# A change to a kernel

A Trainium2 kernel in raw Bass. Each change is traced through the code before it is run; then its result is given, and at the end why.

## The inputs

From the reference program:

~~~python
kernel_name = 'mk_adj_preln_d2_adj_r2_e70964'
_drawn_inputs = setup_inputs
def setup_inputs(seed: int=0):
    np.random.seed(seed)
    _w = jnp.asarray
    def _rec_inputs():
        import jax
        import jax.numpy as jnp
        _gk = jax.random.key(seed)
        x = -0.0005207 + 1.001 * jax.random.normal(jax.random.fold_in(_gk, 1), (4096, 128), jnp.float32)
        _a = jax.random.bernoulli(jax.random.fold_in(_gk, 2), 0.00195312, (4096, 4096))
        _a = jnp.logical_or(_a, jnp.swapaxes(_a, -1, -2))
        _a = jnp.logical_or(_a, jnp.eye(4096, dtype=bool))
        _af = _a.astype(jnp.float32)
        _af = _af * jax.random.uniform(jax.random.fold_in(_gk, 3), (4096, 4096), jnp.float32, 0.05, 2.05)
        adj = _af
        return (x, adj)
    x, adj = _rec_inputs()
    def _L0_gnn_setup():
        import jax, jax.numpy as jnp
        import numpy as np
        N = 4096
        D = 128
        CUTOFF = 1.0
        MU = 1.0
        SIGMA = 0.5
        def sensitivity(r, mu, sigma):
            return jnp.exp(-(1.0 / r - 1.0 / mu) ** 2 / (2.0 * sigma * sigma))
        key = jax.random.key(seed)
        k_z, k_d, k_w = jax.random.split(key, 3)
        z = jax.random.normal(k_z, (N, D), dtype=jnp.float32)
        dist_matrix = jax.random.uniform(k_d, (N, N), dtype=jnp.float32) * 2.0 + 0.05
        W = jax.random.normal(k_w, (D, D), dtype=jnp.float32)
        B = jnp.zeros((D,), dtype=jnp.float32)
        return {'z': z, 'dist_matrix': dist_matrix, 'W': W, 'B': B}
    _L0_gnn_all = _L0_gnn_setup()
    _L0_gnn_in = {k: v for k, v in _L0_gnn_all.items() if k in ('W', 'B')}
    del _L0_gnn_all
    def _L1_gnn_setup():
        import jax, jax.numpy as jnp
        import numpy as np
        N = 4096
        D_IN = 128
        D_OUT = 128
        key = jax.random.key(seed)
        k1, k2, k3 = jax.random.split(key, 3)
        x = jax.random.normal(k1, (N, D_IN), dtype=jnp.float32)
        adj = jax.random.uniform(k2, (N, N), dtype=jnp.float32)
        W = jax.random.normal(k3, (D_OUT, D_IN), dtype=jnp.float32) * (1.0 / np.sqrt(D_IN))
        return {'x': x, 'adj': adj, 'W': W}
    _L1_gnn_all = _L1_gnn_setup()
    _L1_gnn_in = {k: v for k, v in _L1_gnn_all.items() if k in ('W',)}
    del _L1_gnn_all
    return {'x': x, 'adj': adj, 'L0_gnn_W': _L0_gnn_in['W'], 'L0_gnn_B': _L0_gnn_in['B'], 'L1_gnn_W': _L1_gnn_in['W']}
def setup_inputs(seed=0):
    import zlib
    import numpy as np
    out = dict(_drawn_inputs(seed))
    spreads = {'L0_gnn_B': (0.0, 0.435)}
    factors = {}
    for name, (base, spread) in spreads.items():
        noise = np.random.default_rng([zlib.crc32(name.encode()), seed]).standard_normal(out[name].shape)
        drawn = base * np.exp(spread * noise) if base else spread * noise
        out[name] = jnp.asarray(drawn.astype(out[name].dtype))
    for name, factor in factors.items():
        out[name] = (out[name] * factor).astype(out[name].dtype)
    return out
~~~

## The kernel

This version passes the check below.

~~~python
from contextlib import ExitStack
import concourse.bass as bass
from concourse import mybir
P = 128
F32 = mybir.dt.float32
ALU = mybir.AluOpType
ACT = mybir.ActivationFunctionType
AX_X = mybir.AxisListType.X
EPS = 1e-5
CUTOFF = 1.0
LN_GUARD = 2.0 ** -30
G = 8
C4 = 4
Q = 4
B = 32
T = 4
RAW, KEPT, WTS, LATE = 3, 4, 5, 3
LAG = 2
PAIRS = G * C4
UNITS = 2 * PAIRS
ORDER = [[0, 1, 2, 3, 4, 5, 6, 7]]
for turn_row in range(1, G):
    young = turn_row - 1
    ORDER.append([c for c in range(G) if c // 2 != young // 2] + [young ^ 1, young])
def col(u):
    return ORDER[u // G][u % G]
def at_once(u):
    return col(u) < u // G
def spills(u):
    return col(u) >= u // G and (u // G, col(u)) != (G - 1, G - 1)
def spill_count(u):
    return sum(spills(v) for v in range(u % KEPT, u + 1, KEPT))
def once_count(u):
    return sum(at_once(v) for v in range(u + 1))
JOBS = {15: [(0, 0)], 22: [(0, 1)], 23: [(1, 1)],
        30: [(0, 2)], 31: [(1, 2)], 33: [(2, 2)],
        38: [(0, 3)], 39: [(1, 3)], 41: [(2, 3)], 43: [(3, 3)],
        46: [(0, 4)], 47: [(1, 4)], 49: [(2, 4)], 51: [(3, 4)], 53: [(4, 4)],
        55: [(1, 5)], 57: [(2, 5)], 59: [(3, 5)], 61: [(4, 5)], 63: [(5, 5)]}
TAIL = [(2, 6), (3, 6), (4, 6), (5, 6), (6, 6), (0, 5), (0, 6), (1, 6),
        (2, 7), (3, 7), (4, 7), (5, 7), (6, 7), (7, 7), (0, 7), (1, 7)]
IN_TURN = [job for u in sorted(JOBS) for job in JOBS[u]]
LOADED = IN_TURN + [job for job in TAIL if job != (G - 1, G - 1)]
ENDS = [r for r, c in TAIL if c == G - 1]
PE_SUMS = 3
def squared_by_dve(u):
    return u < PE_SUMS * G and u % (4 if u < G else 2) == (3 if u < G else 1)
EARLY_TURNS = 5
STEPS = {"own_rows": (2, 3), "copy_x1t": (1, 2), "turn_x1": (2, 3), "make_x1": (3, 4), "copy_hid": (3, 4),
         "turn_hid": (4, 5), "multiply_support": (5, 6), "make_support": (5, 7), "sum_quads": (1, 1)}
def step_at(g, idx, name):
    return g >= 1 and idx == STEPS[name][g >= EARLY_TURNS]
def dve_squares(u):
    return sum(squared_by_dve(v) for v in range(u + 1))
def act_squares(u):
    return sum(not squared_by_dve(v) for v in range(u + 1))
def first_job(u):
    return sum(len(JOBS[v]) for v in JOBS if v < u)
def late_slot(j):
    if j < len(IN_TURN):
        return j % LATE
    tail = [(len(IN_TURN) + i) % LATE for i in range(LATE)] + [LATE + i for i in range(2 * RAW)]
    return tail[(j - len(IN_TURN)) % len(tail)]
def slot_before(j):
    return max((i for i in range(j) if late_slot(i) == late_slot(j)), default=None)
def slot_count(j):
    return sum(late_slot(i) == late_slot(j) for i in range(j + 1))
def build(nc, x, adj, w0, b0, w1, out):
    N, D = x.shape
    NT = N // P
    ROWS = N // G
    W = N // (C4 * Q)
    ctx = ExitStack()
    with ctx:
        def sb(name, shape):
            return ctx.enter_context(nc.sbuf_tensor(name, shape, F32))
        def ps(name, shape):
            return ctx.enter_context(nc.psum_tensor(name, shape, F32))
        def sem(name):
            return ctx.enter_context(nc.semaphore(name))
        spill = nc.dram_tensor("adj_t_spill", [G, G, P, T * ROWS], F32, kind="Internal").ap()
        ident = sb("ident", [P, P])
        thirty_second = sb("thirty_second", [P, 1])
        quad_sum = sb("quad_sum", [P, Q, B])
        own_quad = sb("own_quad", [P, T, Q, C4])
        ones = sb("ones", [P, B])
        w0_sb = sb("w0_sb", [D, D])
        w1t = sb("w1t", [D, D])
        b_all = sb("b_all", [P, D])
        x1 = sb("x1", [P, NT, D])
        msg = sb("msg", [P, NT, D])
        support = sb("support", [P, NT, D])
        mixed = sb("mixed", [D, 2, ROWS])
        raw = sb("raw", [P, RAW, 16, W])
        kept = sb("kept", [P, KEPT, T, ROWS])
        late = sb("late", [P, LATE, T, ROWS])
        wt = sb("wt", [P, WTS, T, ROWS])
        x1t = sb("x1t", [D, ROWS])
        hid = sb("hid", [P, T, D])
        hid_t = sb("hid_t", [D, ROWS])
        bn = sb("bn", [P, 8, 6])
        mv = sb("mv", [P, NT, 2])
        var0 = sb("var0", [P, NT])
        rs0 = sb("rs0", [P, NT])
        tmp0 = sb("tmp0", [P, 8])
        bn1 = sb("bn1", [P, T, 6])
        mv1 = sb("mv1", [P, T, 2])
        rowpart = sb("rowpart", [P, 2, T, Q, C4])
        rowown = sb("rowown", [P, T, Q, C4])
        pows = sb("pows", [P, 2, T])
        inv = sb("inv", [P, 2, T])
        tmp1 = sb("tmp1", [P, 2, T])
        scale = sb("scale", [P, T])
        dinv = sb("dinv", [P, NT])
        ones_row = late[0:1, 0, 0, 0:P]
        b_row = late[0:1, 0, 0, P:P + D]
        w1_sb = late[:, 0, 1, 0:D]
        END_SLOT = (UNITS - 4) % KEPT
        mix_end = [kept[:, END_SLOT, i, :] for i in range(2)]
        fin = [kept[:, END_SLOT, 2 + i, :].rearrange("p (a d) -> p a d", a=T) for i in range(2)]
        acc0 = ps("acc0", [D, ROWS])
        side = ps("side", [P, ROWS])
        mix = [ps(f"mix{i}", [D, ROWS]) for i in range(6)]
        once_bank = mix + mix[0:2]
        tail_bank = [acc0, side] + mix[2:] + mix[0:2]
        turn_bank = [mix[2], mix[3]]
        msg_bank = [mix[4], mix[5]]
        sum_bank = [mix[0], mix[3], mix[4]]
        x_loaded = [sem(f"x_loaded{i}") for i in range(C4)]
        w_loaded = sem("w_loaded")
        raw_loaded = [sem(f"raw_loaded{i}") for i in range(RAW)]
        spilled = [sem(f"spilled{i}") for i in range(KEPT)]
        late_loaded = [sem(f"late_loaded{i}") for i in range(LATE + 2 * RAW)]
        out_written = [sem(f"out_written{i}") for i in range(2)]
        ident_zeroed = sem("ident_zeroed")
        ident_done = sem("ident_done")
        ones_done = sem("ones_done")
        quads_done = sem("quads_done")
        small_mm = sem("small_mm")
        small_copied = sem("small_copied")
        bn_done = sem("bn_done")
        mv_done = sem("mv_done")
        var_done = sem("var_done")
        rs_ln = sem("rs_ln")
        rs_exp = sem("rs_exp")
        rs_newton = sem("rs_newton")
        h0_done = sem("h0_done")
        h0_turned = sem("h0_turned")
        h0_t_done = sem("h0_t_done")
        m_multiplied = sem("m_multiplied")
        msg_done = sem("msg_done")
        turned = sem("turned")
        summed = sem("summed")
        cut_done = sem("cut_done")
        ln_done = sem("ln_done")
        inv_done = sem("inv_done")
        square_done = sem("square_done")
        quad_done = sem("quad_done")
        tiles_summed = sem("tiles_summed")
        sums_copied = sem("sums_copied")
        wt_done = sem("wt_done")
        acc0_done = sem("acc0_done")
        once_done = sem("once_done")
        late_done = sem("late_done")
        evicted = sem("evicted")
        quads_summed = sem("quads_summed")
        rows_owned = sem("rows_owned")
        rows_summed = sem("rows_summed")
        x1t_copied = sem("x1t_copied")
        x1_turned = sem("x1_turned")
        x1_done = sem("x1_done")
        stats_done = sem("stats_done")
        moments_done = sem("moments_done")
        hid_done = sem("hid_done")
        pows_done = sem("pows_done")
        pows_ln = sem("pows_ln")
        pows_exp = sem("pows_exp")
        newton = sem("newton")
        scale_done = sem("scale_done")
        hid_turned = sem("hid_turned")
        hid_t_done = sem("hid_t_done")
        sup_multiplied = sem("sup_multiplied")
        sup_done = sem("sup_done")
        mix_copied = sem("mix_copied")
        mix_added = sem("mix_added")
        mix_turned = sem("mix_turned")
        out_summed = sem("out_summed")
        out_relu = sem("out_relu")
        out_done = sem("out_done")
        adj_parts = adj.rearrange("(R e h i) (C q w) -> R h C q i e w", e=16, h=2, i=B, C=C4, q=Q)
        x_parts = x.rearrange("(C q k h i) d -> C h q i k d", C=C4, q=Q, k=T, h=2, i=B)
        out_parts = out.rearrange("(C q k h i) d -> C h q i k d", C=C4, q=Q, k=T, h=2, i=B)
        def late_tile(slot):
            if slot < LATE:
                return late[:, slot]
            half = (slot - LATE) % 2
            return raw[:, (slot - LATE) // 2, half * 8:half * 8 + 8].rearrange("p e w -> p (e w)").rearrange(
                "p (k i) -> p k i", k=T)
        def by_tile(t):
            return t.rearrange("d (q k i) -> d k q i", q=Q, k=T)
        def in_tiles(t):
            return t.rearrange("d (k q i) -> d k q i", k=T, q=Q)
        block = ctx.enter_context(nc.Block())
        @block.sync
        def _(sp):
            def load(n):
                g = n // C4
                if n >= RAW:
                    if n - RAW >= PE_SUMS * C4:
                        sp.wait_ge(summed, n - RAW + 1 - PE_SUMS * C4)
                    sp.wait_ge(turned, 2 * (n - RAW + 1))
                for e in range(0, 16, 4):
                    for q in (0, 2, 1, 3):
                        sp.dma_start(raw[q * B:(q + 1) * B, n % RAW, e:e + 4],
                                     adj_parts[g // 2, g % 2, col(2 * n) // 2, q, :, e:e + 4]
                                     ).then_inc(raw_loaded[n % RAW], 16)
            def load_x(c):
                for h in range(2):
                    for q in range(Q):
                        sp.dma_start(x1[q * B:(q + 1) * B, c * 8 + h * T:c * 8 + h * T + T],
                                     x_parts[c, h, q]).then_inc(x_loaded[c], 16)
            def store(u):
                sp.dma_start(spill[u // G, col(u)],
                             kept[:, u % KEPT].rearrange("p k i -> p (k i)")).then_inc(spilled[u % KEPT], 16)
            sp.dma_start(w0_sb[:], w0).then_inc(w_loaded, 16)
            sp.dma_start(w1_sb, w1).then_inc(w_loaded, 16)
            sp.dma_start(b_row, b0.rearrange("(a d) -> a d", a=1)).then_inc(w_loaded, 16)
            load_x(0)
            load(0)
            load_x(1)
            load(1)
            load_x(2)
            load_x(3)
            load(2)
            for u in range(UNITS):
                if spills(u):
                    sp.wait_ge(turned, u + 1)
                    store(u)
                if u % 2 == 1 and u // 2 + RAW < PAIRS:
                    load(u // 2 + RAW)
            for i, r in enumerate(ENDS):
                sp.wait_ge(out_done, i + 1)
                for q in range(Q):
                    sp.dma_start(out_parts[r // 2, r % 2, q],
                                 fin[i % 2][q * B:(q + 1) * B]).then_inc(out_written[i % 2], 16)
            for i in range(2):
                sp.wait_ge(out_written[i], 64 * (G // 2))
        @block.gpsimd
        def _(pool):
            nc.gpsimd.memset(ident[:], 0.0).then_inc(ident_zeroed, 1)
            nc.gpsimd.memset(ones_row, 1.0)
            nc.gpsimd.memset(ones[:], 1.0)
            nc.gpsimd.memset(thirty_second[:], 1.0 / B).then_inc(ones_done, 1)
            pool.wait_ge(ident_zeroed, 1)
            nc.gpsimd.affine_select(out=ident[:], in_=ident[:], compare_op=ALU.not_equal, fill=1.0, base=0,
                                    pattern=[[-1, P]], channel_multiplier=1).then_inc(ident_done, 1)
            for c in range(1, C4):
                pool.wait_ge(mv_done, c + 1)
                for a in range(c * 8, c * 8 + 8):
                    last = nc.gpsimd.tensor_scalar(support[:, a, :], x1[:, a, :], mv[:, a, 0:1], 0.0,
                                                   ALU.subtract, ALU.max)
                last.then_inc(h0_done, 1)
            for j, (r, c) in enumerate(LOADED):
                slot = late_slot(j)
                u = r * G + ORDER[r].index(c)
                before = slot_before(j)
                if before is not None:
                    pool.wait_ge(late_done, before + 1)
                elif slot >= LATE:
                    last_pair = max(n for n in range(PAIRS) if n % RAW == (slot - LATE) // 2)
                    pool.wait_ge(summed, last_pair + 1 - PE_SUMS * C4)
                    pool.wait_ge(turned, 2 * last_pair + 2)
                pool.wait_ge(spilled[u % KEPT], 16 * spill_count(u))
                pool.dma_start(late_tile(slot).rearrange("p k i -> p (k i)"),
                               spill[r, c]).then_inc(late_loaded[slot], 16)
        @block.tensor
        def _(pe):
            def turn_h0(c):
                pe.wait_ge(h0_done, c + 1)
                if c >= 1:
                    pe.wait_ge(h0_t_done, c)
                for a in range(8):
                    last = nc.tensor.transpose(turn_bank[a // 4][:, (a % 4) * P:(a % 4 + 1) * P],
                                               support[:, c * 8 + a, :], ident[:])
                last.then_inc(h0_turned, 1)
            def multiply_msg(c):
                pe.wait_ge(h0_t_done, c + 1)
                if c >= 1:
                    pe.wait_ge(msg_done, c)
                for a in range(8):
                    src = (hid_t, x1t)[a // 4]
                    last = nc.tensor.matmul(msg_bank[a // 4][:, (a % 4) * P:(a % 4 + 1) * P],
                                            src[:, (a % 4) * P:(a % 4 + 1) * P], w0_sb[:], start=True, stop=True)
                last.then_inc(m_multiplied, 1)
            def multiply_weights(u):
                first, last = u % G == 0, u % G == G - 1
                pe.wait_ge(wt_done, u + 1)
                if u < G and u % 2 == 0:
                    pe.wait_ge(msg_done, u // 2 + 1)
                if first and u >= G:
                    pe.wait_ge(x1t_copied, u // G)
                for k in range(T):
                    mm = nc.tensor.matmul(acc0[:], msg[:, col(u) * T + k, :], wt[:, u % WTS, k, :],
                                          start=(first and k == 0), stop=(last and k == T - 1))
                mm.then_inc(acc0_done, 1)
            def mix_once(u):
                g, c = u // G, col(u)
                pe.wait_ge(turned, u + 1)
                if c == g - 1:
                    pe.wait_ge(sup_done, g)
                first = [v for v in range(g * G, g * G + G) if at_once(v)][0] == u
                if first and g >= 6:
                    pe.wait_ge(evicted, g - 5)
                for k in range(T):
                    mm = nc.tensor.matmul(once_bank[g][:], support[:, c * T + k, :], kept[:, u % KEPT, k, :],
                                          start=(first and k == 0), stop=False)
                mm.then_inc(once_done, 1)
            def mix_late(j, bank, start, stop):
                r, c = LOADED[j]
                slot = late_slot(j)
                pe.wait_ge(late_loaded[slot], 16 * slot_count(j))
                pe.wait_ge(sup_done, c + 1)
                for k in range(T):
                    mm = nc.tensor.matmul(bank[:], support[:, c * T + k, :], late_tile(slot)[:, k, :],
                                          start=(start and k == 0), stop=(stop and k == T - 1))
                mm.then_inc(late_done, 1)
            def sum_tiles(u):
                pe.wait_ge(turned, u + 1)
                bank = sum_bank[u // G]
                for k in range(T):
                    mm = nc.tensor.matmul(bank[k * B:(k + 1) * B, :], ones[:], kept[:, u % KEPT, k, :],
                                          start=(u % G == 0), stop=(u % G == G - 1))
                mm.then_inc(tiles_summed, 1)
            def turn_sums(g):
                pe.wait_ge(sums_copied, g + 1)
                for a in range(T):
                    mm = nc.tensor.matmul(side[:, a:a + 1], hid_t[:, a * P:(a + 1) * P], thirty_second[:],
                                          start=True, stop=True)
                mm.then_inc(quads_summed, 1)
            def sum_quads(g):
                pe.wait_ge(summed, C4 * (g + 1 - PE_SUMS))
                if g == PE_SUMS:
                    pe.wait_ge(quads_done, 2)
                nc.tensor.matmul(side[:, 0:T * Q * C4], quad_sum[:].rearrange("p q i -> p (q i)"),
                                 rowpart[:, g % 2].rearrange("p a q c -> p (a q c)"),
                                 start=True, stop=True).then_inc(quads_summed, 1)
            def turn_x1(g):
                pe.wait_ge(x1t_copied, g + 1)
                pe.wait_ge(rows_owned, g + 1)
                for a in range(T):
                    last = nc.tensor.transpose(side[:, a * P:(a + 1) * P], x1t[:, a * P:(a + 1) * P], ident[:])
                last.then_inc(x1_turned, 1)
            def turn_hid(g):
                pe.wait_ge(hid_done, g + 1)
                for a in range(T):
                    last = nc.tensor.transpose(side[:, a * P:(a + 1) * P], hid[:, a, :], ident[:])
                last.then_inc(hid_turned, 1)
            def multiply_support(g):
                pe.wait_ge(hid_t_done, g + 1)
                for a in range(T):
                    mm = nc.tensor.matmul(side[:, a * P:(a + 1) * P], hid_t[:, a * P:(a + 1) * P], w1t[:],
                                          start=True, stop=True)
                mm.then_inc(sup_multiplied, 1)
            pe.wait_ge(ident_done, 1)
            pe.wait_ge(ones_done, 1)
            pe.wait_ge(w_loaded, 48)
            nc.tensor.matmul(side[:, 0:D], ones_row, b_row, start=True, stop=True)
            nc.tensor.transpose(side[:, D:2 * D], w1_sb, ident[:]).then_inc(small_mm, 1)
            pe.wait_ge(small_copied, 1)
            for u in range(UNITS):
                g, idx = u // G, u % G
                if g == 0 and idx % 2 == 0:
                    turn_h0(idx // 2)
                    multiply_msg(idx // 2)
                if g > PE_SUMS and step_at(g, idx, "sum_quads"):
                    sum_quads(g - 1)
                if step_at(g, idx, "turn_hid"):
                    turn_hid(g - 1)
                if step_at(g, idx, "multiply_support"):
                    multiply_support(g - 1)
                if g < PE_SUMS:
                    sum_tiles(u)
                if at_once(u) and idx < G - 1 and not (g >= 6 and idx == 0):
                    mix_once(u)
                if 1 <= g <= PE_SUMS and step_at(g, idx, "sum_quads"):
                    turn_sums(g - 1)
                if step_at(g, idx, "turn_x1"):
                    turn_x1(g - 1)
                if u >= LAG:
                    multiply_weights(u - LAG)
                for i, (r, c) in enumerate(JOBS.get(u, [])):
                    mix_late(first_job(u) + i, mix[r], r == 0 and c == 0, (r, c) in ((0, 4), (1, 5)))
                if g >= 6 and idx == 0:
                    mix_once(u)
                if g >= 1 and idx == G - 1:
                    mix_once(u)
            def turn_out(i):
                r = ENDS[i]
                if r >= 2:
                    pe.wait_ge(mix_copied, i + 1)
                else:
                    pe.wait_ge(mix_added, i - 5)
                for a in range(T):
                    last = nc.tensor.transpose(tail_bank[r][:, a * P:(a + 1) * P], mix_end[i % 2][:, a * P:(a + 1) * P],
                                               ident[:])
                last.then_inc(mix_turned, 1)
            ended = 0
            loads = len(IN_TURN)
            for t, (r, c) in enumerate(TAIL):
                if t == 0:
                    sum_quads(G - 1)
                if t < LAG:
                    multiply_weights(UNITS - LAG + t)
                if t == 3:
                    turn_x1(G - 1)
                if t == 5:
                    turn_hid(G - 1)
                if t == 6:
                    multiply_support(G - 1)
                if (r, c) == (1, 6):
                    pe.wait_ge(sup_done, G)
                if (r, c) == (G - 1, G - 1):
                    for k in range(T):
                        mm = nc.tensor.matmul(tail_bank[r][:], support[:, c * T + k, :],
                                              kept[:, (UNITS - 2) % KEPT, k, :], start=False, stop=(k == T - 1))
                    mm.then_inc(late_done, 1)
                else:
                    mix_late(loads, tail_bank[r], (r, c) in ((0, 5), (1, 6)), c == G - 1)
                    loads += 1
                if c == G - 1:
                    ended += 1
                    if ended >= 2:
                        turn_out(ended - 2)
            turn_out(G - 1)
        @block.scalar
        def _(act):
            def log(u):
                v = wt[:, u % WTS]
                act.wait_ge(cut_done, u + 1)
                nc.scalar.activation(v, v, ACT.Ln, bias=LN_GUARD).then_inc(ln_done, 1)
            def invert(u):
                v = wt[:, u % WTS]
                act.wait_ge(ln_done, u + 1)
                nc.scalar.activation(v, v, ACT.Exp, scale=-1.0).then_inc(inv_done, 1)
            def square(u):
                v = wt[:, u % WTS]
                act.wait_ge(inv_done, u + 1)
                nc.scalar.activation(v, v, ACT.Square, bias=-1.0).then_inc(square_done, 1)
            def weigh(u):
                v = wt[:, u % WTS]
                if squared_by_dve(u):
                    act.wait_ge(quad_done, dve_squares(u))
                    nc.scalar.activation(v, v, ACT.Exp, scale=-2.0, bias=-2.0).then_inc(wt_done, 1)
                else:
                    act.wait_ge(square_done, act_squares(u))
                    nc.scalar.activation(v, v, ACT.Exp, scale=-2.0).then_inc(wt_done, 1)
            def copy_sums(g):
                act.wait_ge(tiles_summed, G * (g + 1))
                if g == 0:
                    act.wait_ge(m_multiplied, C4)
                else:
                    act.wait_ge(sup_multiplied, g)
                nc.scalar.copy(in_tiles(hid_t[:]), by_tile(sum_bank[g][:])).then_inc(sums_copied, 1)
            def std_rows(c):
                v = slice(c * 8, c * 8 + 8)
                act.wait_ge(var_done, c + 1)
                nc.scalar.activation(rs0[:, v], var0[:, v], ACT.Ln).then_inc(rs_ln, 1)
                act.wait_ge(rs_ln, c + 1)
                nc.scalar.activation(rs0[:, v], rs0[:, v], ACT.Exp, scale=-0.5).then_inc(rs_exp, 1)
            def copy_h0(c):
                act.wait_ge(h0_turned, c + 1)
                if c >= 1:
                    act.wait_ge(m_multiplied, c)
                nc.scalar.copy(hid_t[:], turn_bank[0][:])
                nc.scalar.copy(x1t[:], turn_bank[1][:]).then_inc(h0_t_done, 1)
            def copy_x1t(g):
                act.wait_ge(acc0_done, (g + 1) * G)
                nc.scalar.copy(in_tiles(x1t[:]), by_tile(acc0[:])).then_inc(x1t_copied, 1)
            def log_pows(g):
                act.wait_ge(pows_done, g + 1)
                nc.scalar.activation(inv[:], pows[:], ACT.Ln).then_inc(pows_ln, 1)
            def exp_pows(g):
                act.wait_ge(pows_ln, g + 1)
                nc.scalar.activation(inv[:], inv[:], ACT.Exp, scale=-0.5).then_inc(pows_exp, 1)
            def copy_hid(g):
                act.wait_ge(hid_turned, g + 1)
                nc.scalar.copy(hid_t[:], side[:]).then_inc(hid_t_done, 1)
            def evict(r):
                act.wait_ge(late_done, IN_TURN.index((r, r + 4)) + 1)
                nc.scalar.copy(mixed[:, r], mix[r][:]).then_inc(evicted, 1)
            nc.scalar.preload_act_table_set("natural_log_exp_and_others")
            act.wait_ge(small_mm, 1)
            nc.scalar.copy(w1t[:], side[:, D:2 * D])
            nc.scalar.copy(b_all[:], side[:, 0:D]).then_inc(small_copied, 1)
            std_rows(0)
            copy_h0(0)
            for u in range(UNITS):
                g, idx = u // G, u % G
                log(u)
                if u >= 1 and not squared_by_dve(u - 1):
                    square(u - 1)
                invert(u)
                if step_at(g, idx, "copy_x1t"):
                    copy_x1t(g - 1)
                if u >= 1:
                    weigh(u - 1)
                if g == 0 and idx in (1, 3, 5):
                    std_rows((idx + 1) // 2)
                    copy_h0((idx + 1) // 2)
                if 1 <= g <= PE_SUMS and idx == 0:
                    copy_sums(g - 1)
                if g >= 6 and idx == 0:
                    evict(g - 6)
                if step_at(g, idx, "copy_hid"):
                    log_pows(g - 1)
                    copy_hid(g - 1)
                    exp_pows(g - 1)
            square(UNITS - 1)
            weigh(UNITS - 1)
            copy_x1t(G - 1)
            log_pows(G - 1)
            copy_hid(G - 1)
            exp_pows(G - 1)
            for i, r in enumerate(ENDS):
                if r >= 2:
                    if i == 0:
                        act.wait_ge(once_done, once_count(UNITS - 1))
                    act.wait_ge(late_done, len(IN_TURN) + TAIL.index((r, G - 1)) + 1)
                    if i >= 2:
                        act.wait_ge(mix_turned, i - 1)
                    nc.scalar.copy(in_tiles(mix_end[i % 2]), by_tile(tail_bank[r][:])).then_inc(mix_copied, 1)
        @block.vector
        def _(dve):
            def turn(u):
                n, h = u // 2, col(u) % 2
                if u % 2 == 0:
                    dve.wait_ge(raw_loaded[n % RAW], 256 * (n // RAW + 1))
                if u >= KEPT:
                    v = u - KEPT
                    if spills(v):
                        dve.wait_ge(spilled[v % KEPT], 16 * spill_count(v))
                    if at_once(v):
                        dve.wait_ge(once_done, once_count(v))
                dst = kept[:, u % KEPT].rearrange("p k (e i) -> p e k i", i=B)
                src = raw[:, n % RAW].rearrange("p e (k h i) -> p e k h i", k=T, h=2)[:, :, :, h, :]
                nc.vector.transpose(dst, src).then_inc(turned, 1)
            def row_sum(n):
                g, jp = n // C4, n % C4
                if g >= PE_SUMS + 2 and jp == 0:
                    dve.wait_ge(quads_summed, g - 1)
                dst = rowpart[:, g % 2, :, :, jp].rearrange("p a q -> p q a")
                src = raw[:, n % RAW].rearrange("p (q a) w -> p q a w", q=Q)
                nc.vector.tensor_reduce(dst, src, AX_X, ALU.add).then_inc(summed, 1)
            def cut(u):
                v = kept[:, u % KEPT]
                dve.wait_ge(turned, u + 1)
                if u >= WTS:
                    dve.wait_ge(acc0_done, u - WTS + 1)
                nc.vector.scalar_tensor_tensor(out=wt[:, u % WTS], in0=v, scalar=CUTOFF, in1=v, op0=ALU.is_lt,
                                               op1=ALU.mult).then_inc(cut_done, 1)
            def quad(u):
                v = wt[:, u % WTS]
                dve.wait_ge(inv_done, u + 1)
                nc.vector.scalar_tensor_tensor(out=v, in0=v, scalar=-2.0, in1=v, op0=ALU.add,
                                               op1=ALU.mult).then_inc(quad_done, 1)
            def newton_step(y, a, tmp, done, before):
                nc.vector.tensor_tensor(tmp, y, y, ALU.mult).then_inc(done, 1)
                dve.wait_ge(done, before + 1)
                nc.vector.scalar_tensor_tensor(out=tmp, in0=tmp, scalar=-0.5, in1=a, op0=ALU.mult,
                                               op1=ALU.mult).then_inc(done, 1)
                dve.wait_ge(done, before + 2)
                nc.vector.scalar_tensor_tensor(out=y, in0=tmp, scalar=1.5, in1=y, op0=ALU.add,
                                               op1=ALU.mult).then_inc(done, 1)
            def take_moments(c):
                dve.wait_ge(x_loaded[c], 128)
                for a in range(8):
                    last = nc.vector.bn_stats(bn[:, a, :], x1[:, c * 8 + a, :])
                last.then_inc(bn_done, 1)
                dve.wait_ge(bn_done, c + 1)
                for a in range(8):
                    last = nc.vector.bn_aggr(mv[:, c * 8 + a, :], bn[:, a, :])
                last.then_inc(mv_done, 1)
                dve.wait_ge(mv_done, c + 1)
                nc.vector.tensor_scalar(var0[:, c * 8:c * 8 + 8], mv[:, c * 8:c * 8 + 8, 1], EPS, None,
                                        ALU.add).then_inc(var_done, 1)
                if c == 0:
                    for a in range(8):
                        last = nc.vector.tensor_scalar(support[:, a, :], x1[:, a, :], mv[:, a, 0:1], 0.0,
                                                       ALU.subtract, ALU.max)
                    last.then_inc(h0_done, 1)
            def invert_std(c):
                dve.wait_ge(rs_exp, c + 1)
                newton_step(rs0[:, c * 8:c * 8 + 8], var0[:, c * 8:c * 8 + 8], tmp0[:], rs_newton, 3 * c)
            def make_msg(c):
                dve.wait_ge(m_multiplied, c + 1)
                dve.wait_ge(rs_newton, 3 * c + 3)
                if c == 0:
                    dve.wait_ge(small_copied, 1)
                for a in range(8):
                    n = c * 8 + a
                    last = nc.vector.scalar_tensor_tensor(out=msg[:, n, :],
                                                          in0=msg_bank[a // 4][:, (a % 4) * P:(a % 4 + 1) * P],
                                                          scalar=rs0[:, n:n + 1], in1=b_all[:], op0=ALU.mult,
                                                          op1=ALU.add)
                last.then_inc(msg_done, 1)
            def make_quads():
                dve.wait_ge(ident_done, 1)
                quads = ident[:].rearrange("p (q i) -> p q i", q=Q)
                for q in range(Q):
                    nc.vector.tensor_reduce(quad_sum[:, q], ident[:].rearrange("p (q i) -> p i q", q=Q), AX_X, ALU.add)
                for a in range(T):
                    for c in range(C4):
                        last = nc.vector.tensor_reduce(own_quad[:, a, :, c:c + 1], quads, AX_X, ALU.add)
                last.then_inc(quads_done, 2)
            def own_rows(g):
                dve.wait_ge(quads_summed, g + 1)
                if g >= 1:
                    dve.wait_ge(newton, 3 * g)
                if g < PE_SUMS:
                    nc.vector.tensor_copy(pows[:, 0, :], side[:, 0:T]).then_inc(rows_owned, 1)
                    dve.wait_ge(rows_owned, g + 1)
                    return
                if g == PE_SUMS:
                    dve.wait_ge(quads_done, 2)
                nc.vector.tensor_tensor(rowown[:], side[:, 0:T * Q * C4].rearrange("p (a q c) -> p a q c", a=T, q=Q),
                                        own_quad[:], ALU.mult).then_inc(rows_owned, 1)
                dve.wait_ge(rows_owned, g + 1)
                nc.vector.tensor_reduce(pows[:, 0, :], rowown[:].rearrange("p a q c -> p a (q c)"), AX_X,
                                        ALU.add).then_inc(rows_summed, 1)
            def make_x1(g):
                rows = x1[:, g * T:(g + 1) * T, :]
                dve.wait_ge(x1_turned, g + 1)
                nc.vector.tensor_tensor(rows, side[:].rearrange("p (a d) -> p a d", a=T), rows,
                                        ALU.add).then_inc(x1_done, 1)
                dve.wait_ge(x1_done, g + 1)
                for a in range(T):
                    last = nc.vector.bn_stats(bn1[:, a, :], x1[:, g * T + a, :])
                last.then_inc(stats_done, 1)
                dve.wait_ge(stats_done, g + 1)
                for a in range(T):
                    last = nc.vector.bn_aggr(mv1[:, a, :], bn1[:, a, :])
                last.then_inc(moments_done, 1)
                dve.wait_ge(moments_done, g + 1)
                for a in range(T):
                    last = nc.vector.tensor_scalar(hid[:, a, :], x1[:, g * T + a, :], mv1[:, a, 0:1], 0.0,
                                                   ALU.subtract, ALU.max)
                last.then_inc(hid_done, 1)
                if g >= PE_SUMS:
                    dve.wait_ge(rows_summed, g + 1 - PE_SUMS)
                nc.vector.tensor_scalar(pows[:, 0, :], pows[:, 0, :], 1.0, None, ALU.add)
                nc.vector.tensor_scalar(pows[:, 1, :], mv1[:, :, 1], EPS, None, ALU.add).then_inc(pows_done, 1)
            def make_support(g):
                dve.wait_ge(pows_exp, g + 1)
                newton_step(inv[:], pows[:], tmp1[:], newton, g * 3)
                dve.wait_ge(newton, g * 3 + 3)
                nc.vector.tensor_copy(dinv[:, g * T:(g + 1) * T], inv[:, 0, :])
                nc.vector.tensor_tensor(scale[:], inv[:, 0, :], inv[:, 1, :], ALU.mult).then_inc(scale_done, 1)
                dve.wait_ge(scale_done, g + 1)
                dve.wait_ge(sup_multiplied, g + 1)
                for a in range(T):
                    last = nc.vector.tensor_scalar(support[:, g * T + a, :], side[:, a * P:(a + 1) * P],
                                                   scale[:, a:a + 1], None, ALU.mult)
                last.then_inc(sup_done, 1)
            take_moments(0)
            make_quads()
            for u in range(UNITS):
                g, idx = u // G, u % G
                turn(u)
                if g < PE_SUMS:
                    cut(u)
                    if u >= 1 and squared_by_dve(u - 1):
                        quad(u - 1)
                elif u >= 1 and squared_by_dve(u - 1):
                    quad(u - 1)
                if idx % 2 == 1 and g >= PE_SUMS:
                    row_sum(u // 2)
                if g == 0 and idx % 2 == 0:
                    invert_std(idx // 2)
                    if idx < 6:
                        take_moments(idx // 2 + 1)
                elif g == 0:
                    make_msg(idx // 2)
                if g >= PE_SUMS:
                    cut(u)
                if step_at(g, idx, "own_rows"):
                    own_rows(g - 1)
                if step_at(g, idx, "make_x1"):
                    make_x1(g - 1)
                if step_at(g, idx, "make_support"):
                    make_support(g - 1)
            own_rows(G - 1)
            make_x1(G - 1)
            make_support(G - 1)
            def finish(i):
                r = ENDS[i]
                rows = slice(r * T, r * T + T)
                dve.wait_ge(mix_turned, i + 1)
                if i >= 2:
                    dve.wait_ge(out_written[i % 2], 64 * (i // 2))
                nc.vector.tensor_tensor(fin[i % 2], tail_bank[r][:].rearrange("p (a d) -> p a d", a=T),
                                        support[:, rows, :], ALU.add).then_inc(out_summed, 1)
                dve.wait_ge(out_summed, i + 1)
                for a in range(T):
                    last = nc.vector.tensor_scalar(fin[i % 2][:, a, :], fin[i % 2][:, a, :],
                                                   dinv[:, r * T + a:r * T + a + 1], 0.0, ALU.mult, ALU.max)
                last.then_inc(out_relu, 1)
                dve.wait_ge(out_relu, i + 1)
                nc.vector.tensor_tensor(fin[i % 2], fin[i % 2], x1[:, rows, :], ALU.add).then_inc(out_done, 1)
            def add_mixed(i):
                r = ENDS[i]
                dve.wait_ge(late_done, len(IN_TURN) + TAIL.index((r, G - 1)) + 1)
                dve.wait_ge(mix_turned, i - 1)
                dve.wait_ge(evicted, 2)
                nc.vector.tensor_tensor(in_tiles(mix_end[i % 2]), by_tile(tail_bank[r][:]), by_tile(mixed[:, r]),
                                        ALU.add).then_inc(mix_added, 1)
            for i, r in enumerate(ENDS):
                if r < 2:
                    add_mixed(i)
                if i >= 1:
                    finish(i - 1)
            finish(G - 1)
_INS = ["x", "adj", "L0_gnn_W", "L0_gnn_B", "L1_gnn_W"]
def kernel(**inputs):
    import numpy as _np
    import concourse.bacc as _bacc
    from concourse import mybir as _mybir
    from concourse.bass_utils import run_bass_kernel_spmd as _run
    nc = _bacc.Bacc("TRN2", target_bir_lowering=False, num_devices=1)
    arrays, args = {}, []
    for name in _INS:
        a = _np.ascontiguousarray(inputs[name])
        arrays[f"in_{name}_dram"] = a
        args.append(nc.dram_tensor(f"in_{name}_dram", a.shape, _mybir.dt.from_np(a.dtype), kind="ExternalInput").ap())
    shape = inputs["x"].shape
    args.append(nc.dram_tensor("out_0_dram", shape, _mybir.dt.float32, kind="ExternalOutput").ap())
    build(nc, *args)
    r = _run(nc, [arrays], core_ids=[0])
    return r.results[0]["out_0_dram"]
~~~

## The check

Each version is built for the chip and then run in the instruction-level simulator with its race detector on. The run must end, and the outputs must be finite and agree with the reference within bounds. A version can fail by a data race, a semaphore race, a deadlock, NaN or inf, wrong values, a read of memory that it has not written, or a refusal by the build. The simulator fills memory that was never written with NaN and refuses most reads of bytes that still belong to an earlier tile.

## Change 1, to the kernel above

~~~diff
--- before.py
+++ after.py
@@ -14,7 +14,7 @@
 Q = 4
 B = 32
 T = 4
-RAW, KEPT, WTS, LATE = 3, 4, 5, 3
+RAW, KEPT, WTS, LATE = 3, 4, 6, 2
 LAG = 2
 PAIRS = G * C4
 UNITS = 2 * PAIRS
@@ -50,10 +50,28 @@
          "turn_hid": (4, 5), "multiply_support": (5, 6), "make_support": (5, 7), "sum_quads": (1, 1)}
 def step_at(g, idx, name):
     return g >= 1 and idx == STEPS[name][g >= EARLY_TURNS]
+POOL_TURNS = (1, 2, 3, 4)
+POOL_IDX = 2
+POOL_DELAY = 3
+def inverted_by_pool(u):
+    return u // G in POOL_TURNS and u % G == POOL_IDX
+def weigh_order():
+    order = []
+    for u in range(UNITS):
+        if not inverted_by_pool(u):
+            order.append(u)
+        if u + 1 >= POOL_DELAY and inverted_by_pool(u + 1 - POOL_DELAY):
+            order.append(u + 1 - POOL_DELAY)
+    return order
+WEIGHED = weigh_order()
+def act_inverts(u):
+    return sum(not inverted_by_pool(v) for v in range(u + 1))
+def pool_inverts(u):
+    return sum(inverted_by_pool(v) for v in range(u + 1))
+def square_count(u):
+    return sum(not squared_by_dve(v) for v in WEIGHED[:WEIGHED.index(u) + 1])
 def dve_squares(u):
     return sum(squared_by_dve(v) for v in range(u + 1))
-def act_squares(u):
-    return sum(not squared_by_dve(v) for v in range(u + 1))
 def first_job(u):
     return sum(len(JOBS[v]) for v in JOBS if v < u)
 def late_slot(j):
@@ -63,6 +81,11 @@
     return tail[(j - len(IN_TURN)) % len(tail)]
 def slot_before(j):
     return max((i for i in range(j) if late_slot(i) == late_slot(j)), default=None)
+def load_unit(j):
+    before = slot_before(j)
+    if before is None:
+        return G + 2 + j
+    return [u for u in sorted(JOBS) for _ in JOBS[u]][before] + 1
 def slot_count(j):
     return sum(late_slot(i) == late_slot(j) for i in range(j + 1))
 def build(nc, x, adj, w0, b0, w1, out):
@@ -99,6 +122,7 @@
         hid = sb("hid", [P, T, D])
         hid_t = sb("hid_t", [D, ROWS])
         bn = sb("bn", [P, 8, 6])
+        minus_one = sb("minus_one", [P, 1])
         mv = sb("mv", [P, NT, 2])
         var0 = sb("var0", [P, NT])
         rs0 = sb("rs0", [P, NT])
@@ -134,6 +158,7 @@
         out_written = [sem(f"out_written{i}") for i in range(2)]
         ident_zeroed = sem("ident_zeroed")
         ident_done = sem("ident_done")
+        power_set = sem("power_set")
         ones_done = sem("ones_done")
         quads_done = sem("quads_done")
         small_mm = sem("small_mm")
@@ -154,6 +179,7 @@
         cut_done = sem("cut_done")
         ln_done = sem("ln_done")
         inv_done = sem("inv_done")
+        pool_inv_done = sem("pool_inv_done")
         square_done = sem("square_done")
         quad_done = sem("quad_done")
         tiles_summed = sem("tiles_summed")
@@ -250,6 +276,7 @@
             nc.gpsimd.memset(ident[:], 0.0).then_inc(ident_zeroed, 1)
             nc.gpsimd.memset(ones_row, 1.0)
             nc.gpsimd.memset(ones[:], 1.0)
+            nc.gpsimd.memset(minus_one[:], -1.0).then_inc(power_set, 1)
             nc.gpsimd.memset(thirty_second[:], 1.0 / B).then_inc(ones_done, 1)
             pool.wait_ge(ident_zeroed, 1)
             nc.gpsimd.affine_select(out=ident[:], in_=ident[:], compare_op=ALU.not_equal, fill=1.0, base=0,
@@ -260,7 +287,14 @@
                     last = nc.gpsimd.tensor_scalar(support[:, a, :], x1[:, a, :], mv[:, a, 0:1], 0.0,
                                                    ALU.subtract, ALU.max)
                 last.then_inc(h0_done, 1)
-            for j, (r, c) in enumerate(LOADED):
+            def invert(u):
+                v = wt[:, u % WTS].rearrange("p k i -> p (k i)")
+                pool.wait_ge(power_set, 1)
+                pool.wait_ge(cut_done, u + 1)
+                nc.gpsimd.tensor_tensor(v, v, minus_one[:, 0:1].to_broadcast([P, T * ROWS]),
+                                        ALU.pow).then_inc(pool_inv_done, 1)
+            def load_late(j):
+                r, c = LOADED[j]
                 slot = late_slot(j)
                 u = r * G + ORDER[r].index(c)
                 before = slot_before(j)
@@ -273,6 +307,14 @@
                 pool.wait_ge(spilled[u % KEPT], 16 * spill_count(u))
                 pool.dma_start(late_tile(slot).rearrange("p k i -> p (k i)"),
                                spill[r, c]).then_inc(late_loaded[slot], 16)
+            for u in range(G, UNITS):
+                for j in range(len(IN_TURN)):
+                    if load_unit(j) == u:
+                        load_late(j)
+                if inverted_by_pool(u):
+                    invert(u)
+            for j in range(len(IN_TURN), len(LOADED)):
+                load_late(j)
         @block.tensor
         def _(pe):
             def turn_h0(c):
@@ -292,9 +334,10 @@
                     last = nc.tensor.matmul(msg_bank[a // 4][:, (a % 4) * P:(a % 4 + 1) * P],
                                             src[:, (a % 4) * P:(a % 4 + 1) * P], w0_sb[:], start=True, stop=True)
                 last.then_inc(m_multiplied, 1)
-            def multiply_weights(u):
-                first, last = u % G == 0, u % G == G - 1
-                pe.wait_ge(wt_done, u + 1)
+            def multiply_weights(n):
+                u = WEIGHED[n]
+                first, last = n % G == 0, n % G == G - 1
+                pe.wait_ge(wt_done, n + 1)
                 if u < G and u % 2 == 0:
                     pe.wait_ge(msg_done, u // 2 + 1)
                 if first and u >= G:
@@ -440,11 +483,14 @@
                 nc.scalar.activation(v, v, ACT.Ln, bias=LN_GUARD).then_inc(ln_done, 1)
             def invert(u):
                 v = wt[:, u % WTS]
-                act.wait_ge(ln_done, u + 1)
+                act.wait_ge(ln_done, act_inverts(u))
                 nc.scalar.activation(v, v, ACT.Exp, scale=-1.0).then_inc(inv_done, 1)
             def square(u):
                 v = wt[:, u % WTS]
-                act.wait_ge(inv_done, u + 1)
+                if inverted_by_pool(u):
+                    act.wait_ge(pool_inv_done, pool_inverts(u))
+                else:
+                    act.wait_ge(inv_done, act_inverts(u))
                 nc.scalar.activation(v, v, ACT.Square, bias=-1.0).then_inc(square_done, 1)
             def weigh(u):
                 v = wt[:, u % WTS]
@@ -452,7 +498,7 @@
                     act.wait_ge(quad_done, dve_squares(u))
                     nc.scalar.activation(v, v, ACT.Exp, scale=-2.0, bias=-2.0).then_inc(wt_done, 1)
                 else:
-                    act.wait_ge(square_done, act_squares(u))
+                    act.wait_ge(square_done, square_count(u))
                     nc.scalar.activation(v, v, ACT.Exp, scale=-2.0).then_inc(wt_done, 1)
             def copy_sums(g):
                 act.wait_ge(tiles_summed, G * (g + 1))
@@ -496,14 +542,21 @@
             copy_h0(0)
             for u in range(UNITS):
                 g, idx = u // G, u % G
-                log(u)
-                if u >= 1 and not squared_by_dve(u - 1):
+                pooled = u - POOL_DELAY if u >= POOL_DELAY and inverted_by_pool(u - POOL_DELAY) else None
+                if not inverted_by_pool(u):
+                    log(u)
+                if u >= 1 and not squared_by_dve(u - 1) and not inverted_by_pool(u - 1):
                     square(u - 1)
-                invert(u)
+                if not inverted_by_pool(u):
+                    invert(u)
+                if pooled is not None:
+                    square(pooled)
                 if step_at(g, idx, "copy_x1t"):
                     copy_x1t(g - 1)
-                if u >= 1:
+                if u >= 1 and not inverted_by_pool(u - 1):
                     weigh(u - 1)
+                if pooled is not None:
+                    weigh(pooled)
                 if g == 0 and idx in (1, 3, 5):
                     std_rows((idx + 1) // 2)
                     copy_h0((idx + 1) // 2)
@@ -555,12 +608,12 @@
                 v = kept[:, u % KEPT]
                 dve.wait_ge(turned, u + 1)
                 if u >= WTS:
-                    dve.wait_ge(acc0_done, u - WTS + 1)
+                    dve.wait_ge(acc0_done, WEIGHED.index(u - WTS) + 1)
                 nc.vector.scalar_tensor_tensor(out=wt[:, u % WTS], in0=v, scalar=CUTOFF, in1=v, op0=ALU.is_lt,
                                                op1=ALU.mult).then_inc(cut_done, 1)
             def quad(u):
                 v = wt[:, u % WTS]
-                dve.wait_ge(inv_done, u + 1)
+                dve.wait_ge(inv_done, act_inverts(u))
                 nc.vector.scalar_tensor_tensor(out=v, in0=v, scalar=-2.0, in1=v, op0=ALU.add,
                                                op1=ALU.mult).then_inc(quad_done, 1)
             def newton_step(y, a, tmp, done, before):
~~~

### Trace

1. The diff, in order:
   - `WTS` 5→6, `LATE` 3→2.
   - New `inverted_by_pool` (units 10, 18, 26, 34), `WEIGHED`, `act_inverts`, `pool_inverts` and `square_count`; `act_squares` goes.
   - `load_unit` places late loads among Pool's units.
   - New buffer `minus_one` [P,1]; semaphores `power_set`, `pool_inv_done`.
   - Pool: a memset, `invert(u)` by `ALU.pow`, and loads as `load_late`.
   - PE: `multiply_weights(n)` follows `WEIGHED`.
   - ACT: skips log/invert for pooled units, then squares and weighs them three units later.
   - DVE: new wait values in `cut` and `quad`.

2. Space, bytes per partition.
   - x1, msg, support: 49152. mixed 4096. raw 3·16·256·4 = 49152. kept 32768. late 16384. wt 49152. x1t, hid, hid_t: 6144. These come to 206848.
   - Small: ident 512, thirty_second 4, quad_sum 512, own_quad 256, ones 128, w0/w1t/b_all 1536, bn 192, minus_one 4, mv 256, var0 and rs0 256, tmp0 32, bn1 96, mv1 32, rowpart 512, rowown 256, pows/inv/tmp1 96, scale 16, dinv 128. These come to 4824.
   - Total 211672 against about 208 KiB. One slot moved from late to wt, so growth is four bytes plus padding; about 1,200 remain.

3. `WEIGHED`.
   - u=0..9 give 0..9, u=10 gives none, u=11 gives 11, and u=12 gives 12 then 10. So n=10,11,12 are units 11,12,10.
   - Likewise 18 is n=20, 26 is n=28, 34 is n=36. Each stays inside its group of eight, so `start`/`stop` taken from n frame the same eight columns. `msg[:, col(u)*T+k]` and `wt[:, u % WTS]` both use the mapped u.
   - ACT at u=12 weighs 11; at u=13 it runs `weigh(12)` and then `weigh(10)`. `wt_done` counts 11,12,10, which matches PE.

4. Is the square count right?
   - `squared_by_dve` is odd-only in turns 1 and 2 and false from u=24, so all four pooled units are squared by ACT.
   - At u=13 ACT issues `square(12)`, then `square(10)`; `square_count` counts along `WEIGHED` in that order. `weigh(10)` waits for the later count.
   - DVE squares stay ascending: 9, 11, 13. `quad(11)` waits `act_inverts(11)` = 11, which are units 0..9 and 11. Exact.

5. Logs and inverts.
   - `log` increments `ln_done` only for unpooled units; `invert(11)` waits 11, matching. ACT is the only producer of `inv_done`.
   - For unit 10, `square` waits `pool_inv_done` ≥ 1, incremented only by Pool.

6. Could wt slots be overwritten early?
   - With six slots, unit 10 sits in slot 4. `cut(10)` waits `acc0_done` ≥ 5, the matmul of unit 4. Pool's pow waits `cut_done` ≥ 11, and ACT's square waits for Pool.
   - `cut(16)` waits `WEIGHED.index(10)+1` = 13, the PE matmul of unit 10. `cut(17)` waits 11 for unit 11.
   - At the end, `cut(63)` waits 58 for unit 57. Every reuse is closed by `acc0_done`.

7. Does `cut(16)` close a wait cycle?
   - PE performs n=12 at its unit 14. It needs ACT u=13 and Pool `invert(10)`, which needs `cut_done` ≥ 11. DVE has done that before u=16.
   - For `cut(40)`, the value is 37, at PE unit 38. ACT reaches `weigh(34)` at u=37. Nothing there needs cut 40.

8. Late loads with two slots.
   - Job units are 15,22,23,30,31,33,38,39,41,43,46,47,49,51,53,55,57,59,61,63.
   - `load_unit`: j=0→10, 1→11, 2→16, 3→23, 4→24, 5→31, 6→32, 7→34, 8→39, ..., 19→60. All twenty fall once in 8..63, ascending.
   - Tail slots are 0,1,2..7, a cycle of eight; `late_loaded` has 2+6 = 8 semaphores. `late_tile` maps 2..7 to raw slots 0..2.

9. Can a load block Pool ahead of an inversion that PE needs?
   - Before `invert(18)`: j=2 waits `late_done` ≥ 1, PE unit 15.
   - Before `invert(26)`: j=4 waits 3, PE unit 23.
   - Before `invert(34)`: j=7 waits 6, PE unit 33, which has needed weights only to n=31 (ACT u=32).
   - ACT asks for the inverted data at 21, 29 and 37, so no cycle. Spills for those jobs come earlier: (3,3) is unit 30 and loads at j=9, unit 40; (5,5) is unit 46 and loads at unit 60.

10. Late slot 0 holds `ones_row`, `b_row` and `w1_sb`.
    - Load j=0 overwrites it. Pool first passed `mv_done` ≥ 4. DVE's `take_moments(3)` follows `make_msg(0)`, which waits `m_multiplied`; PE issued the small matmuls first and waited `small_copied`. Ordered.
    - Reuse by j=2 waits `late_done` ≥ 1, and j=20 waits `late_done` ≥ 19. The raw-backed slots still wait `summed` and `turned` on their last pair.

11. `minus_one`: the memset raises `power_set` and `invert` waits for it. Pool core order across partitions is also harmless, since each core reads its own partitions. Both pow operands are fp32 in SBUF, 2048 elements each, the second broadcast with step zero. The Trainium skill's GPSIMD page gives elementwise `tensor_tensor` as an SBUF operation there, but does not say whether pow is accepted.

12. Values: `cut` leaves many exact zeros.
    - ACT's path has `bias=LN_GUARD`, giving about 2^30. Pool's pow has no guard, so 0^-1 is +inf.
    - Does it become NaN? `Square` computes inf−1, then inf. `Exp` with scale −2 sees −inf, and the Trainium skill's ScalarE page gives Exp(−Inf) = 0. There is no inf−inf and no 0·inf, and PE reads zero.
    - For v in [0.05,1), the reciprocal agrees with the guarded path to far below the bounds.
    - The infinity stays in `wt` between Pool and ACT. The stated check requires finite outputs; whether an intermediate infinity is refused is not printed.

13. Forecast: orders, counts, slots and space all close. The riskiest new access is Pool's in-place pow on `wt`, closed before by `pool.wait_ge(cut_done, u + 1)` and after by `act.wait_ge(pool_inv_done, pool_inverts(u))`. The transient inf is the main remaining doubt (E), then acceptance of pow (H). The outputs should be finite and right, so a pass is expected with moderate confidence.

Verdict before the run: it passes the check (chance of passing: 60 in 100).

### Result

The version failed with a data race.

~~~text
RaceCondition: Single-core race (core 0)
WRITE(kept) without proper synchronization with prior op READ(kept) which is PE instruction #107, but this WRITE is only synchronized with PE instructions through #106.
Prior Instruction I-1055 :  PE Matmult wait:S[turned]>=7 out=[dt.float32@mix0_set:[[512, 32], [1, 512]]] in=[dt.float32@kept_set+4096:[[8192, 128], [1, 512]], dt.float32@ones_set:[[32, 128], [1, 32]]] start_tensor_calc=False stop_tensor_calc=False tile_size=(128, 32) tile_position=(0, 0) 
Current Instruction I-2845 : DVE StreamTranspose wait:S[spilled2]>=32 out=[dt.float32@kept_set+4096:[[8192, 128], [32, 16], [512, 4], [1, 32]]] in=[dt.float32@raw_set+8192:[[12288, 128], [64, 64], [1, 32]]]  update:S[turned]++1
~~~

## Trying a fix

The message sets DVE's transpose into `kept+4096`, slot 2, against PE #107. `spilled2` >= 32 means the second store from that slot, unit 6, so the writer is `turn(10)`. `turned` >= 7, `ones` and `mix0` identify the reader as `sum_tiles(6)`. `turn` waits for `spilled` and `once_done`, never for `tiles_summed`. With `WTS` 5, `cut(9)` waited for `acc0_done` >= 5, that is `multiply_weights(4)`, which PE issues after `sum_tiles(6)` in unit 6. `WTS` 6 lowers that count to 4, weights 3, issued in unit 5; `make_msg(3)` reaches only the multiplies before the sums, through #106. `turn` must itself wait for `sum_tiles(u - KEPT)`: `tiles_summed` >= v + 1 for every v below 24. That covers all such reuses and keeps six slots.

~~~diff
--- before.py
+++ after.py
@@ -593,4 +593,6 @@
                     if spills(v):
                         dve.wait_ge(spilled[v % KEPT], 16 * spill_count(v))
+                    if v < PE_SUMS * G:
+                        dve.wait_ge(tiles_summed, v + 1)
                     if at_once(v):
                         dve.wait_ge(once_done, once_count(v))
~~~

`sum_tiles` raises `tiles_summed` once per unit in order, so v + 1 closes exactly the read of the slot being rewritten, through `turn(27)`. No wait cycle is expected: the old order also made DVE wait for PE's unit u - 4, and further into it. No buffer or semaphore is added. The later stores and `mix_once` reads keep their waits. The remaining risks are Pool's `ALU.pow` and its infinity from zero, which the race may have hidden. Chance of passing: 77 in 100.

The patched version produced NaN or inf.

~~~text
NonfiniteError: wt has 261695 nonfinite elements, 99.82872009277344%
~~~

### A second try, on top of the first

The run no longer reports the race: the first fault is gone and one it likely hid now shows. The new message counts 261695 nonfinite elements in `wt`; one unit's slot has 128 * 2048 = 262144, so only 449 are finite. `cut` leaves zero wherever the adjacency is zero or at least 1, and edges below 1 are about 0.0039 * 0.475 of a unit, some 490. Change 1's `ALU.pow` raises each zero to -1: infinity. Step 12 saw that infinity; the check refuses it in the buffer. ACT's path adds `LN_GUARD` first, so a zero gives about 2^30. Pool must add the same guard before its power, and wait for it. `power_set` can count it: one for the memset, one per guarded unit. Guarding in Pool leaves `cut` unchanged for the other units.

~~~diff
--- before.py
+++ after.py
@@ -290,6 +290,7 @@
             def invert(u):
                 v = wt[:, u % WTS].rearrange("p k i -> p (k i)")
-                pool.wait_ge(power_set, 1)
                 pool.wait_ge(cut_done, u + 1)
+                nc.gpsimd.tensor_scalar(v, v, LN_GUARD, 0.0, ALU.add, ALU.max).then_inc(power_set, 1)
+                pool.wait_ge(power_set, pool_inverts(u) + 1)
                 nc.gpsimd.tensor_tensor(v, v, minus_one[:, 0:1].to_broadcast([P, T * ROWS]),
                                         ALU.pow).then_inc(pool_inv_done, 1)
~~~

Zeros become 2^-30, so the power gives 2^30, the square about 2^60, both finite in fp32, and the last `Exp` gives zero as in ACT's path. `power_set` reaches `pool_inverts(u) + 1` only after the memset and this unit's guard, so the in-place power is ordered. No space is added. The remaining risks are Pool's two-immediate `tensor_scalar`, or a further fault still hidden. Chance of passing: 85 in 100.

The patched version passed the check.

The last run confirms both patches together, though the patched version was not run on a chip. They cure both faults: `turn` names its PE reader, and Pool's powers meet no zero. The run between showed the wait without the guard; the guard alone was never run. The change stays whole. The price is a wait for `tiles_summed` in `turn(4)` through `turn(27)`, and one more Pool pass per pooled unit; DVE could instead guard after `cut`.

## Why change 1 failed

The base kernel was protected indirectly: `cut` waited for weights that PE multiplied after the sum in the same unit. The deciding rule, that unsynchronized engines need a semaphore between them, is on the Trainium skill's architecture page. A chip has the same hazard: the transpose could replace data still being summed. Whether timing would expose it is not run.

For the second fault, the check refused infinities in the buffer `wt`, not only in the outputs.

The trace in hindsight. Step 13 is the false step. Step 6 asked "Could wt slots be overwritten early?" and ended "Every reuse is closed by `acc0_done`", which holds for `wt` only. No step visited `turn`, `sum_tiles` and the reuse of `kept`, yet step 13 declared that all orders close. It was assumed that raising `WTS` touches only the buffer it sizes.

The printed wait in `cut` showed otherwise. Before the change, `cut(u-1)` implied, once it waited at all, that PE had done `multiply_weights(u-6)` in unit u-4, the unit of `sum_tiles(u-KEPT)`. Listing the waits in `turn(10)`, finding none for `tiles_summed`, and following the new count in `cut(9)` to PE's unit 5 would have exposed it.

The space total, the `WEIGHED` order, the square counts and the late-load units (steps 2, 3, 4 and 8) recount correctly. Step 12 found the infinity and followed it to a harmless zero, leaving open whether it would be refused. The run after the first patch answered that: it is refused. No run showed a wrong output from it.

To carry over. When a ring is deepened, its reuse wait weakens by one step for each slot added: recheck every other buffer, here `kept`, whose readers were covered only through that wait, and list the waits, direct or through other waits, that order each reader before the overwrite. When a computation moves to another engine, move its guard against zero with it.
